# A change to a kernel

A Trainium2 kernel in raw Bass for eight cores. Each change is traced through the code before it is run; then its result is given, and at the end why.

## The inputs

The reference program's inputs, by name, type and shape, before any split over the cores:

~~~text
L0_attn_x: float32 [8, 2048, 1024]
L0_attn_fwd_a_logit: float32 [1024]
L0_attn_fwd_Wx: float32 [1024, 1024]
L0_attn_fwd_bx: float32 [1024]
L0_attn_fwd_Wgx: float32 [1024, 1024]
L0_attn_fwd_bgx: float32 [1024]
L0_attn_fwd_Wga: float32 [1024, 1024]
L0_attn_fwd_bga: float32 [1024]
L0_attn_fwd_Wo: float32 [1024, 1024]
L0_attn_fwd_bo: float32 [1024]
L0_attn_bwd_a_logit: float32 [1024]
L0_attn_bwd_Wx: float32 [1024, 1024]
L0_attn_bwd_bx: float32 [1024]
L0_attn_bwd_Wgx: float32 [1024, 1024]
L0_attn_bwd_bgx: float32 [1024]
L0_attn_bwd_Wga: float32 [1024, 1024]
L0_attn_bwd_bga: float32 [1024]
L0_attn_bwd_Wo: float32 [1024, 1024]
L0_attn_bwd_bo: float32 [1024]
L0_attn_ld_W: float32 [1024, 1024]
L0_attn_ld_b: float32 [1024]
L0_ffn_weights: float32 [1024, 1024]
L0_ffn_scale: float32 [1024]
L0_ffn_bias: float32 [1024]
~~~

## The kernel

This version passes the check below. Lines that stand in the diff are not repeated here, as marked.

~~~python
import numpy as np
import concourse.bass as bass
import concourse.mybir as mybir
from concourse.bass_utils import run_bass_kernel_spmd
F32 = mybir.dt.float32
BF16 = mybir.dt.bfloat16
AF = mybir.ActivationFunctionType
ALU = mybir.AluOpType
D = 1024
# ... lines 10 to 105 stand in the diff
    s_gelu = sem("s_gelu")
    s_p2 = sem("s_p2")
    s_xb = sem("s_xb")
    s_gx = sem("s_gx")
    s_ga = sem("s_ga")
    s_sig = sem("s_sig")
    s_a = sem("s_a")
    s_asq = sem("s_asq")
    s_t = sem("s_t")
# ... lines 115 to 188 stand in the diff
        for oc in range(CH):
            e.wait_ge(d_wx[oc], 16)
            e.dma_start(A4.ap()[:, 8192 + oc * 1024: 8192 + (oc + 1) * 1024], slab("Wxb", oc)
                        ).then_inc(d_wx[8 + oc], 16)
        for n in range(16):
            o = n % CH
            names = ("Wgxf", "Wgaf") if n < 8 else ("Wgxb", "Wgab")
            if n >= 2:
                e.wait_ge(s_gx, n - 1)
            e.dma_start(slab_ap[n % 2], slab(names[0], o)).then_inc(d_slab[n % 2], 16)
# ... lines 199 to 230 stand in the diff
            e.wait_ge(d_wx[n], 16)
            for k in range(CH):
# ... lines 233 to 239 stand in the diff
        for n in range(16):
            xb = A2 if n < CH else A3
            for g in range(2):
                if n == 0:
                    e.wait_ge(s_xb, 15 + g)
                else:
                    e.wait_ge(s_sig, 2 * (n - 1) + g + 1)
# ... lines 247 to 384 stand in the diff
        for i in range(2 * CH):
            c, hh = i // 2, i % 2
            e.wait_ge(d_xp[i % 8], 16 * (i // 8 + 1))
# ... lines 388 to 523 stand in the diff
        e.wait_ge(s_dvec, 1)
        e.tensor_scalar_mul(dvec_sb[:, 16:24], dvec_sb[:, 16:24], 0.5).then_inc(s_dvec, 1)
# ... lines 526 to 531 stand in the diff
            e.wait_ge(s_sig, 2 * n + 2)
            if n >= 2:
                e.wait_ge(s_scan, n - 1)
            e.tensor_single_scalar(ab_ap[p], ga_ap[p], dvec_sb[:, 8 * d + o: 8 * d + o + 1], ALU.mult
                                   ).then_inc(s_a, 1)
            e.tensor_mul(gx_ap[p], gx_ap[p], (A2 if d == 0 else A3).ap()[:, o * 2048:(o + 1) * 2048]
                         ).then_inc(s_gxx, 1)
            e.wait_ge(s_gxx, n + 1)
            e.wait_ge(s_t, n + 1)
            e.tensor_mul(gx_ap[p], gx_ap[p], tb_ap[p]).then_inc(s_xin, 1)
            e.wait_ge(s_xin, n + 1)
            hv = (A1 if d == 0 else A2).ap()[:, o * 2048:(o + 1) * 2048]
            if d == 0:
                e.tensor_tensor_scan(hv, ab_ap[p], gx_ap[p], 0.0, ALU.mult, ALU.add).then_inc(s_scan, 1)
# ... lines 546 to 655 stand in the diff
            tensor_program(e)
        @block.vector
        def _(e):
            vector_program(e)
        @block.scalar
        def _(e):
            scalar_program(e)
        @block.sync
        def _(e):
            sync_program(e)
        @block.gpsimd
        def _(e):
            gpsimd_program(e)
    nc.finalize()
    return nc
_NC_CACHE = {}
def _blocked(w):
    return np.ascontiguousarray(
        w.reshape(8, 128, 8, 128).transpose(1, 2, 0, 3).reshape(128, 8192))
def kernel(L0_attn_x, L0_attn_fwd_a_logit, L0_attn_fwd_Wx, L0_attn_fwd_bx,
           L0_attn_fwd_Wgx, L0_attn_fwd_bgx, L0_attn_fwd_Wga, L0_attn_fwd_bga,
           L0_attn_fwd_Wo, L0_attn_fwd_bo, L0_attn_bwd_a_logit, L0_attn_bwd_Wx,
           L0_attn_bwd_bx, L0_attn_bwd_Wgx, L0_attn_bwd_bgx, L0_attn_bwd_Wga,
           L0_attn_bwd_bga, L0_attn_bwd_Wo, L0_attn_bwd_bo, L0_attn_ld_W,
           L0_attn_ld_b, L0_ffn_weights, L0_ffn_scale, L0_ffn_bias):
    x = np.asarray(L0_attn_x, dtype=np.float32)
    assert x.shape == (B, S, D)
    if "nc" not in _NC_CACHE:
        _NC_CACHE["nc"] = build_program()
    nc = _NC_CACHE["nc"]
    wmap = {
        "Wxf": _blocked(np.asarray(L0_attn_fwd_Wx, np.float32)),
        "Wxb": _blocked(np.asarray(L0_attn_bwd_Wx, np.float32)),
        "Wgxf": _blocked(np.asarray(L0_attn_fwd_Wgx, np.float32)),
        "Wgxb": _blocked(np.asarray(L0_attn_bwd_Wgx, np.float32)),
        "Wgaf": _blocked(np.asarray(L0_attn_fwd_Wga, np.float32)),
        "Wgab": _blocked(np.asarray(L0_attn_bwd_Wga, np.float32)),
        "Wof": _blocked(np.asarray(L0_attn_fwd_Wo, np.float32)),
        "Wob": _blocked(np.asarray(L0_attn_bwd_Wo, np.float32)),
        "Wld": _blocked(np.asarray(L0_attn_ld_W, np.float32)),
        "Wffn": _blocked(np.ascontiguousarray(np.asarray(L0_ffn_weights, np.float32).T)),
    }
    vecs = np.zeros((128, 8 * len(VEC_NAMES)), np.float32)
    vv = {
        "af": L0_attn_fwd_a_logit, "ab": L0_attn_bwd_a_logit,
        "bxf": L0_attn_fwd_bx, "bxb": L0_attn_bwd_bx,
        "bgxf": L0_attn_fwd_bgx, "bgxb": L0_attn_bwd_bgx,
        "bgaf": L0_attn_fwd_bga, "bgab": L0_attn_bwd_bga,
        "bof": L0_attn_fwd_bo, "bob": L0_attn_bwd_bo,
        "ldb": L0_attn_ld_b, "fsc": L0_ffn_scale, "fbi": L0_ffn_bias,
    }
    for nm, v in vv.items():
# ... lines 708 to 718 stand in the diff
~~~

## The check

Each version is built for the chip and then run in the instruction-level simulator with its race detector on. The run must end, and the outputs must be finite and agree with the reference within bounds. A version can fail by a data race, a semaphore race, a deadlock, NaN or inf, wrong values, a read of memory that it has not written, or a refusal by the build. The simulator fills memory that was never written with NaN and refuses most reads of bytes that still belong to an earlier tile. The race detector takes semaphore waits and drains, with what follows from them, as order. Queue order serves between TensorE's matmuls and transposes, except in the row-tile case below; on another engine it does not order a compute instruction's write after an earlier compute instruction's read, whatever the distance. It also counts as data races, when nothing orders them, two engines on one PSUM bank and 32-partition quadrant, reads included; two matmuls from different row tiles of one tiling mode into one bank and quadrant; and two Pool instructions in which different Q7 cores both read or both write the same 16 partitions, the cores being counted from each operand's start partition. A wait on an engine's compute instruction covers its earlier compute instructions. Most reads of SBUF or PSUM bytes last written under another tensor's name are refused, padding included.

## Change 1, to the kernel above

~~~diff
--- before.py
+++ after.py
@@ -10,96 +10,92 @@
 S = 2048
 B = 8
 CH = 8
-HF = S // 2
 NT = 4
 EPS = 1e-5
 VEC_NAMES = ["af", "ab", "bxf", "bxb", "bgxf", "bgxb", "bgaf", "bgab",
              "bof", "bob", "ldb", "fsc", "fbi"]
 VCOL = {n: i * 8 for i, n in enumerate(VEC_NAMES)}
 W_NAMES = ["Wxf", "Wxb", "Wgxf", "Wgxb", "Wgaf", "Wgab", "Wof", "Wob", "Wld", "Wffn"]
+TAIL = [("WO", 0), ("LD", 0), ("WO", 1), ("FF", 0), ("LD", 1), ("WO", 2),
+        ("FF", 1), ("LD", 2), ("WO", 3), ("LD", 3), ("FF", 2), ("FF", 3)]
+NORMS = [st for st in TAIL if st[0] != "WO"]
+LN_OF = {st: i for i, st in enumerate(NORMS)}
 def build_program():
     nc = bass.Bass("TRN2", target_bir_lowering=False)
-    x_hbm = nc.dram_tensor("x", [D, S], F32, kind="ExternalInput")
+    x_hbm = nc.dram_tensor("x", [128, 4 * 4096], F32, kind="ExternalInput")
     w_hbm = {}
     for wn in W_NAMES:
         w_hbm[wn] = nc.dram_tensor(wn, [128, CH * D], F32, kind="ExternalInput")
     vecs_hbm = nc.dram_tensor("vecs", [128, 8 * len(VEC_NAMES)], F32, kind="ExternalInput")
-    out_hbm = nc.dram_tensor("out", [D, S], F32, kind="ExternalOutput")
+    out_hbm = nc.dram_tensor("out", [128, 4 * 4096], F32, kind="ExternalOutput")
     A1 = nc.alloc_sbuf_tensor("A1", [128, 16384], BF16)
     A2 = nc.alloc_sbuf_tensor("A2", [128, 16384], BF16)
     A3 = nc.alloc_sbuf_tensor("A3", [128, 16384], BF16)
     A4 = nc.alloc_sbuf_tensor("A4", [128, 16384], BF16)
-    A5 = nc.alloc_sbuf_tensor("A5", [128, 26624], BF16)
+    A5 = nc.alloc_sbuf_tensor("A5", [128, 16384], BF16)
+    SL = nc.alloc_sbuf_tensor("SL", [128, 4096], BF16)
+    WO = nc.alloc_sbuf_tensor("WO", [128, 16384], BF16)
+    sq_sb = nc.alloc_sbuf_tensor("sq_sb", [128, 3 * 512], BF16)
+    c_sb = nc.alloc_sbuf_tensor("c_sb", [128, 2 * 512], F32)
     vecs_sb = nc.alloc_sbuf_tensor("vecs_sb", [128, 8 * len(VEC_NAMES)], F32)
     dvec_sb = nc.alloc_sbuf_tensor("dvec_sb", [128, 48], F32)
-    ones_sb = nc.alloc_sbuf_tensor("ones_sb", [128, 1], BF16)
-    onesf_sb = nc.alloc_sbuf_tensor("onesf_sb", [1, 128], F32)
-    onesb_sb = nc.alloc_sbuf_tensor("onesb_sb", [1, 128], BF16)
-    srbf = nc.alloc_sbuf_tensor("srbf", [1, 4096], BF16)
-    srows = nc.alloc_sbuf_tensor("srows", [1, 4112], F32)
-    psA = nc.alloc_psum_tensor("psA", [128, 2048], F32)
-    psB = nc.alloc_psum_tensor("psB", [128, 2048], F32)
-    ps_half = [psA, psB]
+    ones_sb = nc.alloc_sbuf_tensor("ones_sb", [128, 128], BF16)
+    ps = nc.alloc_psum_tensor("ps", [128, 4096], F32)
     def f32v(arena, byte_off, n):
         return arena.ap()[:, byte_off // 2: byte_off // 2 + 2 * n].bitcast(F32)
-    R1, R2, R3, R4, R5, R6 = 0, 16384, 24576, 32768, 36864, 45056
     def vcol(nm, o):
         return vecs_sb[:, VCOL[nm] + o: VCOL[nm] + o + 1]
-    def ps_ap(slot, lo, hi):
-        base = (slot % 2) * 1024
-        return ps_half[slot // 2].ap()[:, base + lo: base + hi]
-    def bc_ap(slot):
-        return bass.AP(ps_half[slot // 2], (slot % 2) * 1024, [[2048, 128], [0, 2], [1, 1024]])
+    def bank(b, n=1):
+        return ps.ap()[:, b * 512:(b + n) * 512]
+    def bank_twice(b):
+        return bass.AP(ps, b * 512, [[4096, 128], [0, 2], [1, 512]])
     def wtile(base_ap, o, k):
         return base_ap[:, o * 1024 + k * 128: o * 1024 + (k + 1) * 128]
     def slab(wn, o):
         return w_hbm[wn].ap()[:, o * 1024:(o + 1) * 1024]
-    eps_ap = srows.ap()[0:1, 4096:4097]
-    xp_ap = ([f32v(A5, R1 + 4096 * i, 1024) for i in range(4)] +
-             [f32v(A5, R3, 1024), f32v(A5, R3 + 4096, 1024),
-              f32v(A5, R5, 1024), f32v(A5, R5 + 4096, 1024)])
-    A4f = A4.ap().bitcast(F32)
-    gx_ap = [A4f[:, 0:2048], f32v(A5, R1, 2048)]
-    ga_ap = [A4f[:, 2048:4096], f32v(A5, R1 + 8192, 2048)]
-    ab_ap = [A4f[:, 4096:6144], f32v(A5, R3, 2048)]
-    tb_ap = [A4f[:, 6144:8192], f32v(A5, R5, 2048)]
-    slab_ap = [A5.ap()[:, 8192 + i * 1024: 8192 + (i + 1) * 1024] for i in range(4)]
-    wob_ap = slab_ap
-    wof_ap = [A5.ap()[:, R6 // 2 + i * 1024: R6 // 2 + (i + 1) * 1024] for i in range(4)]
-    wt_ap = [f32v(A5, R6, 1024), f32v(A5, R6 + 4096, 1024)]
-    xc_ap = [f32v(A5, R1 + 4096 * i, 1024) for i in range(4)]
-    u_ap = [f32v(A5, R3, 1024), f32v(A5, R3 + 4096, 1024)]
-    rsq_ap = [A5.ap()[:, R4 // 2: R4 // 2 + 1024], A5.ap()[:, R4 // 2 + 1024: R4 // 2 + 2048]]
-    x1bf = A2.ap()
-    rsq6_ap = [x1bf[:, 8192 + k * 1024: 8192 + (k + 1) * 1024] for k in range(CH)]
-    rsq8_ap = [A4.ap()[:, k * 1024:(k + 1) * 1024] for k in range(CH)]
-    r2bf_ap = [A5.ap()[:, R1 // 2 + k * 1024: R1 // 2 + (k + 1) * 1024] for k in range(CH)]
-    r2f = [A3.ap().bitcast(F32), A1.ap().bitcast(F32)]
-    out_ap = [f32v(A5, R5, 1024), f32v(A5, R5 + 4096, 1024)]
-    out3 = f32v(A5, R5, 2048).rearrange("p (c t) -> p c t", c=2)
-    ln2u3 = f32v(A5, R6, 2048).rearrange("p (c t) -> p c t", c=2)
-    srow = [srows.ap()[0:1, i * 1024:(i + 1) * 1024] for i in range(4)]
-    hi_ap = [srbf.ap()[0:1, 0:1024], srbf.ap()[0:1, 2048:3072]]
-    lo_ap = [srbf.ap()[0:1, 1024:2048], srbf.ap()[0:1, 3072:4096]]
-    albe_ap = [f32v(A5, R2, 1024), f32v(A5, R2 + 4096, 1024)]
-    def albe_bc(i):
-        return albe_ap[i].unsqueeze(1).to_broadcast((128, 2, 1024))
-    def r1view(h):
-        return A1.ap()[:, h * 8192:(h + 1) * 8192]
-    def x1view(h):
-        return A2.ap()[:, h * 8192:(h + 1) * 8192]
+    def pair(ap2):
+        return ap2.rearrange("p (c t) -> p c t", c=2)
+    eps_ap = dvec_sb[:, 40:41]
+    xp_ap = [f32v(A5, 4096 * i, 1024) for i in range(8)]
+    gx_ap = [f32v(A4, 0, 2048), f32v(A5, 0, 2048)]
+    ga_ap = [f32v(A4, 8192, 2048), f32v(A5, 8192, 2048)]
+    ab_ap = [f32v(A4, 16384, 2048), f32v(A5, 16384, 2048)]
+    tb_ap = [f32v(A4, 24576, 2048), f32v(A5, 24576, 2048)]
+    slab_ap = [SL.ap()[:, i * 1024:(i + 1) * 1024] for i in range(4)]
+    wt_ap = [f32v(SL, 0, 1024), f32v(SL, 4096, 1024)]
+    wof, wob = WO.ap()[:, 0:8192], WO.ap()[:, 8192:16384]
+    wld, wsg = A3.ap()[:, 0:8192], A3.ap()[:, 8192:16384]
+    def xq(q, k, n=1):
+        return f32v(A4, (q % 2) * 16384 + k * 2048, 512 * n)
+    def g2(k):
+        return A5.ap()[:, k * 512:(k + 1) * 512]
+    def r1(q, k, n=1):
+        base = A5.ap()[:, 4096:8192] if q < 3 else A2.ap()[:, 0:4096]
+        return base[:, k * 512:(k + n) * 512]
+    def r2(q, k, n=1):
+        return f32v(A5, 16384 + k * 2048, 512 * n) if q < 3 else f32v(A1, k * 2048, 512 * n)
+    def sq1(i):
+        return sq_sb.ap()[:, (i % 3) * 512:(i % 3 + 1) * 512]
+    def sq2(i):
+        return SL.ap()[:, (i % 4) * 512:(i % 4 + 1) * 512]
+    def r2b(i):
+        return SL.ap()[:, 2048 + (i % 4) * 512: 2048 + (i % 4 + 1) * 512]
+    def cv(ln):
+        return c_sb.ap()[:, (ln % 2) * 512:(ln % 2 + 1) * 512]
+    def cv_twice(ln):
+        return cv(ln).unsqueeze(1).to_broadcast((128, 2, 512))
+    def mean_bank(st):
+        return 4 if st[0] == "LD" else 6
     sem = nc.alloc_semaphore
     d_vecs = sem("d_vecs")
     d_xp = [sem(f"d_xp{i}") for i in range(8)]
     d_wx = [sem(f"d_wx{i}") for i in range(16)]
     d_slab = [sem(f"d_slab{i}") for i in range(4)]
-    d_wof = [sem(f"d_wof{i}") for i in range(4)]
-    d_wob = [sem(f"d_wob{i}") for i in range(4)]
+    d_wo = [sem(f"d_wo{i}") for i in range(16)]
     d_wld = [sem(f"d_wld{i}") for i in range(8)]
     d_wt = [sem(f"d_wt{i}") for i in range(2)]
-    d_xc = [sem(f"d_xc{i}") for i in range(4)]
-    d_out = [sem(f"d_out{i}") for i in range(2)]
-    d_last = [sem(f"d_last{i}") for i in range(8)]
+    d_xq = [sem(f"d_xq{i}") for i in range(4)]
+    d_out = [sem(f"d_out{i}") for i in range(4)]
     s_const = sem("s_const")
     s_ae = sem("s_ae")
     s_dvec = sem("s_dvec")
@@ -115,74 +111,67 @@
     s_gxx = sem("s_gxx")
     s_xin = sem("s_xin")
     s_scan = sem("s_scan")
-    s_wof = sem("s_wof")
-    s_wob = sem("s_wob")
+    s_sgn = sem("s_sgn")
+    s_wo = sem("s_wo")
     s_u = sem("s_u")
     s_g2 = sem("s_g2")
+    s_xx = sem("s_xx")
     s_ld = sem("s_ld")
-    s_xx = sem("s_xx")
     s_r1 = sem("s_r1")
-    s_sq = sem("s_sq")
+    s_sq1 = sem("s_sq1")
     s_st = sem("s_st")
-    s_sgn = sem("s_sgn")
     s_msq = sem("s_msq")
-    s_nmean = sem("s_nmean")
     s_var = sem("s_var")
     s_lnv = sem("s_lnv")
     s_rstd = sem("s_rstd")
-    s_hi = sem("s_hi")
-    s_lo = sem("s_lo")
-    s_bc = sem("s_bc")
-    s_albe = sem("s_albe")
-    s_be = sem("s_be")
-    s_ap = sem("s_ap")
+    s_d1 = sem("s_d1")
     s_x1 = sem("s_x1")
     s_ff = sem("s_ff")
     s_rl = sem("s_rl")
-    s_rl2 = sem("s_rl2")
     s_r2 = sem("s_r2")
     s_r2b = sem("s_r2b")
+    s_sq2 = sem("s_sq2")
+    s_d2 = sem("s_d2")
     s_o = sem("s_o")
+    def store(e, q, pk):
+        e.wait_ge(s_o, 4 * q + pk + 1)
+        e.dma_start(out_hbm.ap()[:, q * 4096 + pk * 1024: q * 4096 + (pk + 1) * 1024], r2(q, 2 * pk, 2)
+                    ).then_inc(d_out[pk], 16)
     def sync_program(e):
         e.dma_start(vecs_sb[:], vecs_hbm.ap()).then_inc(d_vecs, 16)
         for i in range(0, 2 * CH, 2):
-            c, hh = i // 2, i % 2
             if i >= 8:
                 e.wait_ge(s_gelu, i - 7)
-            e.dma_start(xp_ap[i % 8], x_hbm.ap()[c * 128:(c + 1) * 128, hh * 1024:(hh + 1) * 1024]
-                        ).then_inc(d_xp[i % 8], 16)
-        for n in range(2 * CH):
-            o, h = n % CH, n // CH
-            if n < 3:
-                e.wait_ge(s_scan, 16)
-            else:
-                e.wait_ge(s_u, max(n - 3, 1))
-            e.dma_start(xc_ap[n % 4], x_hbm.ap()[o * 128:(o + 1) * 128, h * HF:(h + 1) * HF]
-                        ).then_inc(d_xc[n % 4], 16)
-        for n in range(2 * CH):
-            o, h = n % CH, n // CH
-            if n < 4:
-                e.wait_ge(s_u, 13 + n)
-            else:
-                e.wait_ge(s_xx, n - 3)
-            e.dma_start(xc_ap[n % 4], x_hbm.ap()[o * 128:(o + 1) * 128, h * HF:(h + 1) * HF]
-                        ).then_inc(d_xc[n % 4], 16)
-            oc = n - 3
-            if 0 <= oc < CH:
+            load_xp(e, i)
+        e.wait_ge(s_scan, 15)
+        for q in range(2):
+            load_xq(e, q)
+            for oc in range(4 * q, 4 * q + 4):
                 if oc < 2:
-                    e.wait_ge(s_wof, 14 + 2 * oc)
+                    e.wait_ge(s_gx, 16)
+                    e.wait_ge(s_ga, 16)
                 else:
                     e.wait_ge(s_sgn, oc - 1)
                 e.dma_start(wt_ap[oc % 2], slab("Wffn", oc)).then_inc(d_wt[oc % 2], 16)
+        e.wait_ge(s_r1, 8)
+        load_xq(e, 2)
         for pk in range(4):
-            e.wait_ge(s_o, pk + 1)
-            k = 2 * pk
-            e.dma_start(out_hbm.ap()[k * 128:(k + 1) * 128, 0:HF], out_ap[0]).then_inc(d_out[0], 16)
-        for pk in range(4):
-            e.wait_ge(s_o, 4 + pk + 1)
-            k = 2 * pk + 1
-            e.dma_start(out_hbm.ap()[k * 128:(k + 1) * 128, HF:S],
-                        r2f[0][:, k * 1024:(k + 1) * 1024]).then_inc(d_last[k], 16)
+            store(e, 0, pk)
+        e.wait_ge(s_r1, 16)
+        load_xq(e, 3)
+        for q in range(1, 3):
+            for pk in range(4):
+                store(e, q, pk)
+        for pk in range(0, 4, 2):
+            store(e, 3, pk)
+    def load_xp(e, i):
+        c, hh = i // 2, i % 2
+        src = x_hbm.ap().rearrange("p (q k t) -> p q k t", q=4, k=8)[:, 2 * hh:2 * hh + 2, c, :]
+        e.dma_start(xp_ap[i % 8].rearrange("p (q t) -> p q t", q=2), src).then_inc(d_xp[i % 8], 16)
+    def load_xq(e, q):
+        for a in range(2):
+            e.dma_start(xq(q, 4 * a, 4), x_hbm.ap()[:, q * 4096 + a * 2048: q * 4096 + (a + 1) * 2048]
+                        ).then_inc(d_xq[2 * (q % 2) + a], 16)
     def gpsimd_program(e):
         for oc in range(CH):
             e.dma_start(A4.ap()[:, oc * 1024:(oc + 1) * 1024], slab("Wxf", oc)).then_inc(d_wx[oc], 16)
@@ -199,32 +188,22 @@
             if n >= 2:
                 e.wait_ge(s_ga, n - 1)
             e.dma_start(slab_ap[2 + n % 2], slab(names[1], o)).then_inc(d_slab[2 + n % 2], 16)
-        for m in range(4):
-            q = m % 2
-            for j in range(4):
-                if m > 0:
-                    e.wait_ge(s_wof, 4 * (m - 1) + j + 1)
-                e.dma_start(wof_ap[j], slab("Wof", q * 4 + j)).then_inc(d_wof[j], 16)
-            for j in range(4):
-                if m == 0:
-                    e.wait_ge(s_gx if j < 2 else s_ga, 15 + j % 2)
-                else:
-                    e.wait_ge(s_wob, 4 * (m - 1) + j + 1)
-                e.dma_start(wob_ap[j], slab("Wob", q * 4 + j)).then_inc(d_wob[j], 16)
-            if m < 2:
-                for j in range(4):
-                    oc = m * 4 + j
-                    if oc == 0:
-                        e.wait_ge(s_scan, 15)
-                    e.dma_start(A4.ap()[:, oc * 1024:(oc + 1) * 1024], slab("Wld", oc)).then_inc(d_wld[oc], 16)
-        for pk in range(4):
-            e.wait_ge(s_o, pk + 1)
-            k = 2 * pk + 1
-            e.dma_start(out_hbm.ap()[k * 128:(k + 1) * 128, 0:HF], out_ap[1]).then_inc(d_out[1], 16)
+            e.dma_start(WO.ap()[:, n * 1024:(n + 1) * 1024], slab("Wof" if n < 8 else "Wob", o)
+                        ).then_inc(d_wo[n], 16)
+        e.wait_ge(s_ga, 16)
+        e.wait_ge(s_gxx, 16)
+        for oc in range(CH):
+            e.dma_start(wtile_slab(wld, oc), slab("Wld", oc)).then_inc(d_wld[oc], 16)
+        for q in range(4):
+            for k in range(CH):
+                e.wait_ge(s_u, 8 * q + k + 1)
+                e.tensor_scalar(xq(q, k), xq(q, k), 2.0, vcol("ldb", k), ALU.mult, ALU.add).then_inc(s_xx, 1)
+    def wtile_slab(base, oc):
+        return base[:, oc * 1024:(oc + 1) * 1024]
     def tensor_program(e):
         for n in range(16):
             d, o = n // CH, n % CH
-            ps = ps_half[n % 2]
+            b0 = 4 * (n % 2)
             wv = A4.ap()[:, 8192 * d: 8192 * (d + 1)]
             if n >= 2:
                 e.wait_ge(s_xb, n - 1)
@@ -233,7 +212,7 @@
                 for t in range(NT):
                     if n == 0 and t % 2 == 0:
                         e.wait_ge(s_gelu, 2 * k + t // 2 + 1)
-                    mm = e.matmul(ps.ap()[:, t * 512:(t + 1) * 512], wtile(wv, o, k),
+                    mm = e.matmul(bank(b0 + t), wtile(wv, o, k),
                                   A1.ap()[:, k * 2048 + t * 512: k * 2048 + (t + 1) * 512],
                                   start=k == 0, stop=k == CH - 1)
             mm.then_inc(s_p2, 1)
@@ -247,138 +226,89 @@
                 e.wait_ge(d_slab[2 * g + n % 2], 16 * (n // 2 + 1))
                 for k in range(CH):
                     for t in range(NT):
-                        mm = e.matmul(ps_half[g].ap()[:, t * 512:(t + 1) * 512],
-                                      slab_ap[2 * g + n % 2][:, k * 128:(k + 1) * 128],
+                        mm = e.matmul(bank(4 * g + t), slab_ap[2 * g + n % 2][:, k * 128:(k + 1) * 128],
                                       xb.ap()[:, k * 2048 + t * 512: k * 2048 + (t + 1) * 512],
                                       start=k == 0, stop=k == CH - 1)
                 mm.then_inc(s_ga if g else s_gx, 1)
+        def stats(st, o):
+            ln, q = LN_OF[st], st[1]
+            if o == 0 and ln >= 2:
+                prev = [s for s in NORMS[:ln] if s[0] == st[0]][-1]
+                e.wait_ge(s_d1 if st[0] == "LD" else s_d2, 4 * (prev[1] + 1))
+            mb = mean_bank(st)
+            if st[0] == "LD":
+                e.wait_ge(s_r1, 8 * q + o + 1)
+                e.matmul(bank(mb), ones_sb.ap(), r1(q, o), start=o == 0, stop=o == CH - 1)
+                e.wait_ge(s_sq1, 8 * q + o + 1)
+                e.matmul(bank(mb + 1), ones_sb.ap(), sq1(8 * q + o), start=o == 0, stop=o == CH - 1
+                         ).then_inc(s_st, 1)
+            else:
+                e.wait_ge(s_r2b, 8 * q + o + 1)
+                e.matmul(bank(mb), ones_sb.ap(), r2b(8 * q + o), start=o == 0, stop=o == CH - 1)
+                e.wait_ge(s_sq2, 8 * q + o + 1)
+                e.matmul(bank(mb + 1), ones_sb.ap(), sq2(8 * q + o), start=o == 0, stop=o == CH - 1
+                         ).then_inc(s_st, 1)
+        def hcol(arena, q, k):
+            return arena.ap()[:, k * 2048 + q * 512: k * 2048 + (q + 1) * 512]
+        def bank_free(i, o):
+            st, po = (TAIL[i], o - 4) if o >= 4 else (TAIL[i - 1], o + 4)
+            done = {"WO": s_g2, "LD": s_r1, "FF": s_rl}[st[0]]
+            e.wait_ge(done, 8 * st[1] + po + 1)
         e.wait_ge(s_scan, 8)
-        for m in range(4):
-            h, q = m // 2, m % 2
-            for j in range(4):
-                if m == 0:
-                    e.wait_ge(s_sig, 31 + j // 2)
+        for o in range(CH):
+            e.wait_ge(s_sig, 31 + o // 4)
+            e.wait_ge(d_wo[o], 16)
+            for k in range(CH):
+                e.matmul(bank(o), wtile(wof, o, k), hcol(A1, 0, k), start=k == 0, stop=False)
+        for o in range(CH):
+            e.wait_ge(d_wo[8 + o], 16)
+            for k in range(CH):
+                if o == 0:
+                    e.wait_ge(s_scan, 8 + k + 1)
+                mm = e.matmul(bank(o), wtile(wob, o, k), hcol(A2, 0, k), start=False, stop=k == CH - 1)
+            mm.then_inc(s_wo, 1)
+        e.wait_ge(s_const, 1)
+        for i in range(1, len(TAIL)):
+            st = TAIL[i]
+            kind, q = st
+            before = TAIL[i - 1]
+            for o in range(CH):
+                if i == 1 and o < 4:
+                    e.wait_ge(s_g2, o + 5)
                 else:
-                    e.wait_ge(s_u, 4 * (m - 1) + j + 1)
-                e.wait_ge(d_wof[j], 16 * (m + 1))
-                for k in range(CH):
-                    for t in range(2):
-                        mm = e.matmul(ps_ap(j, t * 512, (t + 1) * 512), wof_ap[j][:, k * 128:(k + 1) * 128],
-                                      A1.ap()[:, k * 2048 + h * HF + t * 512: k * 2048 + h * HF + (t + 1) * 512],
-                                      start=k == 0, stop=False)
-                mm.then_inc(s_wof, 1)
-            for j in range(4):
-                e.wait_ge(d_wob[j], 16 * (m + 1))
-                for k in range(CH):
-                    if m == 0 and j == 0:
-                        e.wait_ge(s_scan, 8 + k + 1)
-                    for t in range(2):
-                        mm = e.matmul(ps_ap(j, t * 512, (t + 1) * 512), wob_ap[j][:, k * 128:(k + 1) * 128],
-                                      A2.ap()[:, k * 2048 + h * HF + t * 512: k * 2048 + h * HF + (t + 1) * 512],
-                                      start=False, stop=k == CH - 1)
-                mm.then_inc(s_wob, 1)
-        def sums(src, slot, k, sem_inc):
-            for t in range(2):
-                mm = e.matmul(ps_ap(slot, t * 512, (t + 1) * 512)[0:1, :], ones_sb.ap()[:],
-                              src[:, t * 512:(t + 1) * 512], start=k == 0, stop=k == CH - 1)
-            if sem_inc:
-                mm.then_inc(s_st, 1)
-        def ld_block(n):
-            h, o = n // CH, n % CH
-            if n < 2:
-                e.wait_ge(s_u, 13 + n)
-            else:
-                e.wait_ge(s_r1, n - 1)
-            if h == 0:
-                e.wait_ge(d_wld[o], 16)
-            if o == 0:
-                e.wait_ge(s_g2, 8 * (h + 1))
-            for k in range(CH):
-                for t in range(2):
-                    mm = e.matmul(ps_ap(o % 2, t * 512, (t + 1) * 512), wtile(A4.ap()[:, 0:8192], o, k),
-                                  A3.ap()[:, k * 2048 + h * HF + t * 512: k * 2048 + h * HF + (t + 1) * 512],
-                                  start=k == 0, stop=k == CH - 1)
-            mm.then_inc(s_ld, 1)
-        def stats1(h, o):
-            if o == 0 and h == 0:
-                e.wait_ge(s_const, 4)
-                e.wait_ge(s_u, 16)
-            if o == 0 and h == 1:
-                e.wait_ge(s_albe, 2)
-            e.wait_ge(s_r1, h * CH + o + 1)
-            sums(r1view(h)[:, o * 1024:(o + 1) * 1024], 2, o, False)
-            e.wait_ge(s_sq, h * CH + o + 1)
-            sums(rsq_ap[o % 2] if h == 0 else rsq6_ap[o], 3, o, True)
-        def bcast(t, i):
-            e.wait_ge(s_hi, 2 * t + i + 1)
-            for c in range(2):
-                e.matmul(ps_ap(2 + i, c * 512, (c + 1) * 512), onesb_sb.ap()[:],
-                         hi_ap[i][:, c * 512:(c + 1) * 512], start=True, stop=False)
-            e.wait_ge(s_lo, 2 * t + i + 1)
-            for c in range(2):
-                mm = e.matmul(ps_ap(2 + i, c * 512, (c + 1) * 512), onesb_sb.ap()[:],
-                              lo_ap[i][:, c * 512:(c + 1) * 512], start=False, stop=True)
-            mm.then_inc(s_bc, 1)
-        def bcast32(r, slot):
-            for c in range(2):
-                mm = e.matmul(ps_ap(slot, c * 512, (c + 1) * 512), onesf_sb.ap()[:],
-                              srow[r][:, c * 512:(c + 1) * 512], start=True, stop=True)
-            mm.then_inc(s_bc, 1)
-        for o in range(CH):
-            ld_block(o)
-            if o >= 2:
-                stats1(0, o - 2)
-        stats1(0, 6)
-        stats1(0, 7)
-        for o in range(CH):
-            ld_block(8 + o)
-            if o == 1:
-                bcast(0, 0)
-            if o == 2:
-                bcast(0, 1)
-            if o >= 4:
-                stats1(1, 2 * (o - 4))
-                stats1(1, 2 * (o - 4) + 1)
-        for h in range(2):
-            for o in range(CH):
-                n = h * CH + o
-                if n < 2:
-                    e.wait_ge(s_r1, 15 + n)
-                    e.wait_ge(s_sgn, 8)
+                    bank_free(i, o)
+                if kind == "WO":
+                    for k in range(CH):
+                        e.matmul(bank(o % 4), wtile(wof, o, k), hcol(A1, q, k), start=k == 0, stop=False)
+                    for k in range(CH):
+                        mm = e.matmul(bank(o % 4), wtile(wob, o, k), hcol(A2, q, k), start=False,
+                                      stop=k == CH - 1)
+                    mm.then_inc(s_wo, 1)
+                elif kind == "LD":
+                    if q == 0:
+                        e.wait_ge(d_wld[o], 16)
+                    for k in range(CH):
+                        if o == 0:
+                            e.wait_ge(s_g2, 8 * q + k + 1)
+                        mm = e.matmul(bank(o % 4), wtile(wld, o, k), g2(k), start=k == 0, stop=k == CH - 1)
+                    mm.then_inc(s_ld, 1)
                 else:
-                    e.wait_ge(s_rl, n - 1)
-                for k in range(CH):
-                    if o == 0 and k % 2 == 0:
-                        e.wait_ge(s_x1, 4 * h + k // 2 + 1)
-                    for t in range(2):
-                        mm = e.matmul(ps_ap(o % 2, t * 512, (t + 1) * 512), wtile(A4.ap()[:, 8192:16384], o, k),
-                                      x1view(h)[:, k * 1024 + t * 512: k * 1024 + (t + 1) * 512],
-                                      start=k == 0, stop=k == CH - 1)
-                mm.then_inc(s_ff, 1)
-                if o == 0:
-                    bcast(1 + h, 0)
-                    bcast(1 + h, 1)
-                if o >= 6:
-                    if o == 6:
-                        e.wait_ge(s_albe, 2 * (h + 2))
-                    e.wait_ge(s_r2b, h * CH + o - 6 + 1)
-                    sums(r2bf_ap[o - 6], 2, o - 6, False)
-            for k in range(2, CH):
-                e.wait_ge(s_r2b, h * CH + k + 1)
-                sums(r2bf_ap[k], 2, k, False)
-            for k in range(CH):
-                e.wait_ge(s_sq, 16 + h * CH + k + 1)
-                sums(rsq8_ap[k], 3, k, True)
-        e.wait_ge(s_rstd, 4)
-        bcast32(3, 2)
-        e.wait_ge(s_be, 4)
-        bcast32(2, 3)
+                    if q == 0:
+                        e.wait_ge(s_sgn, o + 1)
+                    for k in range(CH):
+                        if o == 0 and k % 2 == 0:
+                            e.wait_ge(s_x1, 4 * q + k // 2 + 1)
+                        mm = e.matmul(bank(o % 4), wtile(wsg, o, k), r1(q, k), start=k == 0, stop=k == CH - 1)
+                    mm.then_inc(s_ff, 1)
+                if o < 2 and before[0] != "WO":
+                    stats(before, 6 + o)
+                if o >= 2 and kind != "WO":
+                    stats(st, o - 2)
+        stats(TAIL[-1], 6)
+        stats(TAIL[-1], 7)
     def scalar_program(e):
-        for i in range(1, 2 * CH, 2):
-            if i < 8:
-                c, hh = i // 2, i % 2
-                e.dma_start(xp_ap[i], x_hbm.ap()[c * 128:(c + 1) * 128, hh * 1024:(hh + 1) * 1024]
-                            ).then_inc(d_xp[i], 16)
+        for i in range(1, CH, 2):
+            load_xp(e, i)
         e.wait_ge(d_vecs, 16)
         e.activation(dvec_sb[:, 0:8], vecs_sb[:, VCOL["af"]:VCOL["af"] + 8], AF.Sigmoid).then_inc(s_ae, 1)
         e.activation(dvec_sb[:, 8:16], vecs_sb[:, VCOL["ab"]:VCOL["ab"] + 8], AF.Sigmoid).then_inc(s_ae, 1)
@@ -388,136 +318,91 @@
             e.activation(A1.ap()[:, c * 2048 + hh * 1024: c * 2048 + (hh + 1) * 1024],
                          xp_ap[i % 8], AF.Gelu_apprx_tanh).then_inc(s_gelu, 1)
             if i + 8 < 2 * CH and i % 2 == 1:
-                j = i + 8
                 e.wait_ge(s_gelu, i + 1)
-                e.dma_start(xp_ap[j % 8], x_hbm.ap()[(j // 2) * 128:(j // 2 + 1) * 128, 1024:2048]
-                            ).then_inc(d_xp[j % 8], 16)
+                load_xp(e, i + 8)
         for n in range(16):
             o = n % CH
             e.wait_ge(s_p2, n + 1)
-            e.activation((A2 if n < CH else A3).ap()[:, o * 2048:(o + 1) * 2048], ps_half[n % 2].ap()[:],
+            e.activation((A2 if n < CH else A3).ap()[:, o * 2048:(o + 1) * 2048], bank(4 * (n % 2), 4),
                          AF.Identity, bias=vcol("bxf" if n < CH else "bxb", o)).then_inc(s_xb, 1)
         for n in range(16):
             o, p = n % CH, n % 2
             e.wait_ge(s_gx, n + 1)
             if n >= 2:
                 e.wait_ge(s_scan, n - 1)
-            e.activation(gx_ap[p], psA.ap()[:], AF.Sigmoid, bias=vcol("bgxf" if n < CH else "bgxb", o)
+            e.activation(gx_ap[p], bank(0, 4), AF.Sigmoid, bias=vcol("bgxf" if n < CH else "bgxb", o)
                          ).then_inc(s_sig, 1)
             e.wait_ge(s_ga, n + 1)
-            e.activation(ga_ap[p], psB.ap()[:], AF.Sigmoid, bias=vcol("bgaf" if n < CH else "bgab", o)
+            e.activation(ga_ap[p], bank(4, 4), AF.Sigmoid, bias=vcol("bgaf" if n < CH else "bgab", o)
                          ).then_inc(s_sig, 1)
             e.wait_ge(s_a, n + 1)
             e.activation(tb_ap[p], ab_ap[p], AF.Square).then_inc(s_asq, 1)
             e.wait_ge(s_asq, n + 1)
             e.activation(tb_ap[p], tb_ap[p], AF.Sqrt, bias=1.0, scale=-1.0).then_inc(s_t, 1)
-        for n in range(16):
-            o, h = n % CH, n // CH
-            e.wait_ge(s_u, n + 1)
-            e.activation(A3.ap()[:, o * 2048 + h * HF: o * 2048 + (h + 1) * HF], u_ap[n % 2],
-                         AF.Gelu_apprx_tanh, bias=dvec_sb[:, 16 + o:17 + o]).then_inc(s_g2, 1)
-        def twice_x(n):
-            if n < 2:
-                e.wait_ge(s_g2, 15 + n)
-            else:
-                e.wait_ge(s_r1, n - 1)
-            e.wait_ge(d_xc[n % 4], 16 * (4 + n // 4 + 1))
-            e.activation(u_ap[n % 2], xc_ap[n % 4], AF.Copy, scale=2.0).then_inc(s_xx, 1)
-        def moments(t):
-            s1ps = ps_ap(2, 0, 1024)[0:1, :]
-            e.wait_ge(s_st, 8 * (t + 1))
-            if t > 0:
-                e.wait_ge(s_lo, 2 * t)
-            e.activation(srow[2], s1ps, AF.Square, scale=1.0 / float(np.sqrt(D))).then_inc(s_msq, 1)
-            e.activation(srow[0], s1ps, AF.Identity, scale=-1.0 / D).then_inc(s_nmean, 1)
-        def log_var(t):
-            e.wait_ge(s_var, t + 1)
-            e.activation(srow[1], srow[2], AF.Ln, bias=eps_ap, scale=1.0 / D).then_inc(s_lnv, 1)
-        def rstd(t):
-            e.wait_ge(s_lnv, t + 1)
-            e.activation(srow[3], srow[1], AF.Exp, scale=-0.5).then_inc(s_rstd, 1)
-        def high(t, i):
-            if t > 0:
-                e.wait_ge(s_bc, 2 * t)
-            if i == 0:
-                e.wait_ge(s_rstd, t + 1)
-            else:
-                e.wait_ge(s_be, t + 1)
-            e.activation(hi_ap[i], srow[3 if i == 0 else 2], AF.Identity).then_inc(s_hi, 1)
-        def spread(t, i):
-            if t == 2:
-                e.wait_ge(s_x1, 8)
-            e.wait_ge(s_bc, 2 * t + i + 1)
-            e.activation(albe_ap[i], ps_ap(2 + i, 0, 1024), AF.Identity).then_inc(s_albe, 1)
-        def chain(t):
-            moments(t)
-            log_var(t)
-            rstd(t)
-            high(t, 0)
-            spread(t, 0)
-            high(t, 1)
-            spread(t, 1)
-        def square1(h, o):
-            e.wait_ge(s_r1, h * CH + o + 1)
-            if h == 0 and o >= 2:
-                e.wait_ge(s_st, o - 1)
-            e.activation(rsq_ap[o % 2] if h == 0 else rsq6_ap[o], r1view(h)[:, o * 1024:(o + 1) * 1024],
-                         AF.Square).then_inc(s_sq, 1)
-        for o in range(CH):
-            twice_x(o)
-            square1(0, o)
-        moments(0)
-        log_var(0)
-        twice_x(8)
-        rstd(0)
-        high(0, 0)
-        e.wait_ge(s_wob, 16)
-        spread(0, 0)
-        twice_x(9)
-        high(0, 1)
-        spread(0, 1)
-        twice_x(10)
-        square1(1, 0)
-        for o in range(3, CH):
-            twice_x(8 + o)
-            square1(1, o - 2)
-        square1(1, 6)
-        square1(1, 7)
-        for h in range(2):
-            chain(1 + h)
+        def gelu_u(q, o):
+            e.wait_ge(s_u, 8 * q + o + 1)
+            e.activation(g2(o), bank(o if q == 0 else o % 4), AF.Gelu_apprx_tanh, bias=dvec_sb[:, 16 + o:17 + o]
+                         ).then_inc(s_g2, 1)
+        def square1(q, o):
+            i = 8 * q + o
+            e.wait_ge(s_r1, i + 1)
+            if i >= 3:
+                j = i - 3
+                e.wait_ge(s_st, 8 * LN_OF[("LD", j // 8)] + j % 8 + 1)
+            e.activation(sq1(i), r1(q, o), AF.Square).then_inc(s_sq1, 1)
+        def relu(q, o):
+            e.wait_ge(s_ff, 8 * q + o + 1)
+            if 1 <= q < 3 and o % 2 == 0:
+                e.wait_ge(d_out[o // 2], 16 * q)
+            e.activation(r2(q, o), bank(o % 4), AF.Relu, bias=dvec_sb[:, 32 + o:33 + o],
+                         scale=dvec_sb[:, 24 + o:25 + o]).then_inc(s_rl, 1)
+        def square2(q, o):
+            i = 8 * q + o
+            e.wait_ge(s_r2, i + 1)
+            if i >= 4:
+                j = i - 4
+                e.wait_ge(s_st, 8 * LN_OF[("FF", j // 8)] + j % 8 + 1)
+            e.activation(sq2(i), r2(q, o), AF.Square, bias=dvec_sb[:, 41:42]).then_inc(s_sq2, 1)
+        def mean_squared(st):
+            ln = LN_OF[st]
+            e.wait_ge(s_st, 8 * ln + 8)
+            if ln >= 2:
+                prev = NORMS[ln - 2]
+                e.wait_ge(s_x1 if prev[0] == "LD" else s_o, 4 * prev[1] + 4)
+            e.activation(cv(ln), bank(mean_bank(st)), AF.Square).then_inc(s_msq, 1)
+        def rstd(st):
+            ln = LN_OF[st]
+            e.wait_ge(s_var, ln + 1)
+            e.activation(cv(ln), cv(ln), AF.Ln).then_inc(s_lnv, 1)
+            e.wait_ge(s_lnv, ln + 1)
+            e.activation(cv(ln), cv(ln), AF.Exp, scale=-0.5).then_inc(s_rstd, 1)
+        for i, st in enumerate(TAIL):
+            kind, q = st
+            before = TAIL[i - 1]
             for o in range(CH):
-                n = h * CH + o
-                e.wait_ge(s_ff, n + 1)
-                if n < 2:
-                    e.wait_ge(s_r1, 15 + n)
+                if kind == "WO":
+                    gelu_u(q, o)
+                elif kind == "LD":
+                    square1(q, o)
                 else:
-                    e.wait_ge(s_r2, n - 1)
-                e.activation(u_ap[o % 2], ps_ap(o % 2, 0, 1024), AF.Relu, bias=dvec_sb[:, 32 + o:33 + o],
-                             scale=dvec_sb[:, 24 + o:25 + o]).then_inc(s_rl, 1)
-                e.wait_ge(s_rl, n + 1)
-                e.activation(u_ap[o % 2], u_ap[o % 2], AF.Relu, bias=dvec_sb[:, 40:41], scale=-1.0
-                             ).then_inc(s_rl2, 1)
-                for k in ([o - 2] if 2 <= o < 7 else [5, 6, 7] if o == 7 else []):
-                    e.wait_ge(s_r2b, h * CH + k + 1)
-                    e.activation(rsq8_ap[k], r2bf_ap[k], AF.Square).then_inc(s_sq, 1)
-        moments(3)
-        log_var(3)
-        rstd(3)
+                    relu(q, o)
+                    if o > 0:
+                        square2(q, o - 1)
+                if o == 1 and i > 0 and before[0] != "WO":
+                    mean_squared(before)
+                if o == 2 and i > 0 and before[0] != "WO":
+                    rstd(before)
+            if kind == "FF":
+                square2(q, 7)
+        mean_squared(TAIL[-1])
+        rstd(TAIL[-1])
+        for pk in range(1, 4, 2):
+            store(e, 3, pk)
         for pk in range(4):
-            e.wait_ge(s_o, 4 + pk + 1)
-            k = 2 * pk
-            e.dma_start(out_hbm.ap()[k * 128:(k + 1) * 128, HF:S],
-                        r2f[0][:, k * 1024:(k + 1) * 1024]).then_inc(d_last[k], 16)
-        for i in range(2):
-            e.wait_ge(d_out[i], 64)
-        for k in range(CH):
-            e.wait_ge(d_last[k], 16)
+            e.wait_ge(d_out[pk], 64)
     def vector_program(e):
-        e.memset(eps_ap, EPS)
-        e.memset(ones_sb[:], 1.0).then_inc(s_const, 1)
-        e.memset(onesf_sb[:], 1.0).then_inc(s_const, 1)
-        e.memset(onesb_sb[:], 1.0).then_inc(s_const, 1)
-        e.memset(dvec_sb[:, 40:41], 200.0).then_inc(s_const, 1)
+        e.memset(ones_sb[:], 1.0 / D).then_inc(s_const, 1)
+        e.memset(dvec_sb[:, 41:42], -100.0).then_inc(s_const, 1)
         e.wait_ge(d_vecs, 16)
         e.tensor_add(dvec_sb[:, 16:24], vecs_sb[:, VCOL["bof"]:VCOL["bof"] + 8],
                      vecs_sb[:, VCOL["bob"]:VCOL["bob"] + 8]).then_inc(s_dvec, 1)
@@ -526,6 +411,7 @@
         e.tensor_scalar_mul(dvec_sb[:, 24:32], vecs_sb[:, VCOL["fsc"]:VCOL["fsc"] + 8], 2.0).then_inc(s_dvec, 1)
         e.tensor_scalar_add(dvec_sb[:, 32:40], vecs_sb[:, VCOL["fbi"]:VCOL["fbi"] + 8], 100.0).then_inc(s_dvec, 1)
         e.wait_ge(s_dvec, 4)
+        e.wait_ge(s_const, 2)
         e.wait_ge(s_ae, 2)
         for n in range(16):
             d, o, p = n // CH, n % CH, n % 2
@@ -546,110 +432,83 @@
             else:
                 e.tensor_tensor_scan(hv[:, ::-1], ab_ap[p][:, ::-1], gx_ap[p][:, ::-1], 0.0,
                                      ALU.mult, ALU.add).then_inc(s_scan, 1)
-        e.wait_ge(s_scan, 16)
-        for n in range(16):
-            e.wait_ge(s_wob, n + 1)
-            e.wait_ge(d_xc[n % 4], 16 * (n // 4 + 1))
-            if n >= 2:
-                e.wait_ge(s_g2, n - 1)
-            e.scalar_tensor_tensor(u_ap[n % 2], ps_ap(n % 4, 0, 1024), 0.5, xc_ap[n % 4], ALU.mult, ALU.add
-                                   ).then_inc(s_u, 1)
-        def res1(n):
-            h, o = n // CH, n % CH
-            e.wait_ge(s_ld, n + 1)
-            e.wait_ge(s_xx, n + 1)
-            e.scalar_tensor_tensor(r1view(h)[:, o * 1024:(o + 1) * 1024], ps_ap(o % 2, 0, 1024),
-                                   vcol("ldb", o), u_ap[o % 2], ALU.add, ALU.add).then_inc(s_r1, 1)
-        def variance(t):
-            e.wait_ge(s_msq, t + 1)
-            e.tensor_sub(srow[2], ps_ap(3, 0, 1024)[0:1, :], srow[2]).then_inc(s_var, 1)
-        def low(t, i):
-            e.wait_ge(s_hi, 2 * t + i + 1)
-            e.tensor_sub(lo_ap[i], srow[3 if i == 0 else 2], hi_ap[i]).then_inc(s_lo, 1)
-        def shift(t):
-            e.wait_ge(s_rstd, t + 1)
-            e.wait_ge(s_var, t + 1)
-            e.tensor_mul(srow[2], srow[0], srow[3]).then_inc(s_be, 1)
-        def low_shift(t):
-            e.wait_ge(s_be, t + 1)
-            low(t, 1)
-        def apply1(h, pk):
-            lo, hi = h * 8192 + pk * 2048, h * 8192 + (pk + 1) * 2048
-            r1v = A1.ap()[:, lo:hi].rearrange("p (c t) -> p c t", c=2)
-            x1v = A2.ap()[:, lo:hi].rearrange("p (c t) -> p c t", c=2)
-            e.wait_ge(s_albe, 2 * h + 1)
-            if pk == 0:
-                e.wait_ge(s_r1, 8 * (h + 1))
-            e.tensor_tensor(x1v, r1v, albe_bc(0), ALU.mult).then_inc(s_ap, 1)
-            e.wait_ge(s_ap, 4 * h + pk + 1)
-            e.wait_ge(s_albe, 2 * h + 2)
-            e.tensor_tensor(x1v, x1v, albe_bc(1), ALU.add).then_inc(s_x1, 1)
-        def apply2(pk):
-            e.wait_ge(s_albe, 5)
-            if pk > 0:
-                e.wait_ge(s_o, pk)
-            r2v = r2f[0][:, pk * 2048:(pk + 1) * 2048].rearrange("p (c t) -> p c t", c=2)
-            e.tensor_tensor(ln2u3, r2v, albe_bc(0), ALU.mult).then_inc(s_ap, 1)
-            e.wait_ge(s_ap, 8 + pk + 1)
-            e.wait_ge(s_albe, 6)
-            if pk > 0:
-                e.wait_ge(d_out[0], 16 * pk)
-                e.wait_ge(d_out[1], 16 * pk)
-            e.tensor_tensor(out3, ln2u3, albe_bc(1), ALU.add).then_inc(s_o, 1)
-        for o in range(CH):
-            e.wait_ge(d_wt[o % 2], 16 * (o // 2 + 1))
-            e.tensor_scalar(A4.ap()[:, 8192 + o * 1024: 8192 + (o + 1) * 1024], wt_ap[o % 2], 0.0, 0.5,
-                            ALU.is_ge, ALU.subtract).then_inc(s_sgn, 1)
-            res1(o)
-        variance(0)
-        res1(8)
-        low(0, 0)
-        shift(0)
-        res1(9)
-        low_shift(0)
-        apply1(0, 0)
-        res1(10)
-        apply1(0, 1)
-        apply1(0, 2)
-        res1(11)
-        apply1(0, 3)
-        for n in range(12, 16):
-            res1(n)
-        for h in range(2):
-            variance(1 + h)
-            low(1 + h, 0)
-            shift(1 + h)
-            low_shift(1 + h)
+        def mix(q, o):
+            e.wait_ge(s_wo, 8 * q + o + 1)
+            if o % 4 == 0:
+                e.wait_ge(d_xq[2 * (q % 2) + o // 4], 16 * (q // 2 + 1))
+            b = bank(o if q == 0 else o % 4)
+            e.scalar_tensor_tensor(b, b, 0.5, xq(q, o), ALU.mult, ALU.add).then_inc(s_u, 1)
+        def sign(oc):
+            e.wait_ge(d_wt[oc % 2], 16 * (oc // 2 + 1))
+            e.tensor_scalar(wtile_slab(wsg, oc), wt_ap[oc % 2], 0.0, 0.5, ALU.is_ge, ALU.subtract
+                            ).then_inc(s_sgn, 1)
+        def res1(q, o):
+            e.wait_ge(s_ld, 8 * q + o + 1)
+            e.wait_ge(s_xx, 8 * q + o + 1)
+            e.tensor_tensor(r1(q, o), bank(o % 4), xq(q, o), ALU.add).then_inc(s_r1, 1)
+        def res2(q, o):
+            i = 8 * q + o
+            e.wait_ge(s_rl, i + 1)
+            e.scalar_tensor_tensor(r2(q, o), r2(q, o), 200.0, r1(q, o), ALU.min, ALU.add).then_inc(s_r2, 1)
+            e.wait_ge(s_r2, i + 1)
+            if i >= 4:
+                j = i - 4
+                e.wait_ge(s_st, 8 * LN_OF[("FF", j // 8)] + j % 8 + 1)
+            e.tensor_scalar_add(r2b(i), r2(q, o), -100.0).then_inc(s_r2b, 1)
+        def variance(st):
+            ln = LN_OF[st]
+            e.wait_ge(s_msq, ln + 1)
+            e.scalar_tensor_tensor(cv(ln), bank(mean_bank(st) + 1), EPS, cv(ln), ALU.add, ALU.subtract
+                                   ).then_inc(s_var, 1)
+        def centre(st, pk):
+            kind, q = st
+            if kind == "LD":
+                e.wait_ge(s_st, 8 * LN_OF[st] + 8)
+                v = pair(r1(q, 2 * pk, 2))
+                e.tensor_tensor(v, v, bank_twice(4), ALU.subtract).then_inc(s_d1, 1)
+            else:
+                e.wait_ge(s_sq2, 8 * q + 8)
+                v = pair(r2(q, 2 * pk, 2))
+                e.scalar_tensor_tensor(v, v, -100.0, bank_twice(6), ALU.add, ALU.subtract).then_inc(s_d2, 1)
+        def scale(st, pk):
+            kind, q = st
+            ln = LN_OF[st]
+            e.wait_ge(s_rstd, ln + 1)
+            if kind == "LD":
+                e.wait_ge(s_d1, 4 * q + pk + 1)
+                v = pair(r1(q, 2 * pk, 2))
+                e.tensor_tensor(v, v, cv_twice(ln), ALU.mult).then_inc(s_x1, 1)
+            else:
+                e.wait_ge(s_d2, 4 * q + pk + 1)
+                v = pair(r2(q, 2 * pk, 2))
+                e.tensor_tensor(v, v, cv_twice(ln), ALU.mult).then_inc(s_o, 1)
+        def norm_step(st, j):
+            if j == 0:
+                variance(st)
+            elif j == 1:
+                centre(st, 0)
+                centre(st, 1)
+            elif j == 2:
+                centre(st, 2)
+                centre(st, 3)
+            elif j <= 6:
+                scale(st, j - 3)
+        for i, st in enumerate(TAIL):
+            kind, q = st
+            before = TAIL[i - 1] if i > 0 else ("WO", 0)
             for o in range(CH):
-                n = h * CH + o
-                if o % 2 == 0:
-                    if h == 0:
-                        apply1(1, o // 2)
-                    else:
-                        apply2(o // 2)
-                e.wait_ge(s_rl2, n + 1)
-                if n == 8:
-                    e.wait_ge(s_x1, 8)
-                e.scalar_tensor_tensor(r2f[h][:, o * 1024:(o + 1) * 1024], u_ap[o % 2], -1.0,
-                                       x1view(h)[:, o * 1024:(o + 1) * 1024], ALU.mult, ALU.add
-                                       ).then_inc(s_r2, 1)
-                e.wait_ge(s_r2, n + 1)
-                if n == 0:
-                    e.wait_ge(s_xx, 16)
-                if n == 8:
-                    e.wait_ge(s_st, 24)
-                e.tensor_copy(r2bf_ap[o], r2f[h][:, o * 1024:(o + 1) * 1024]).then_inc(s_r2b, 1)
-        variance(3)
-        shift(3)
-        for pk in range(4):
-            dst = r2f[0][:, pk * 2048:(pk + 1) * 2048].rearrange("p (c t) -> p c t", c=2)
-            r2v = r2f[1][:, pk * 2048:(pk + 1) * 2048].rearrange("p (c t) -> p c t", c=2)
-            e.wait_ge(s_bc, 7)
-            e.wait_ge(s_o, 4)
-            e.tensor_tensor(dst, r2v, bc_ap(2), ALU.mult).then_inc(s_ap, 1)
-            e.wait_ge(s_ap, 12 + pk + 1)
-            e.wait_ge(s_bc, 8)
-            e.tensor_tensor(dst, dst, bc_ap(3), ALU.add).then_inc(s_o, 1)
+                if kind == "WO":
+                    mix(q, o)
+                    if q == 0:
+                        sign(o)
+                elif kind == "LD":
+                    res1(q, o)
+                else:
+                    res2(q, o)
+                if o >= 1 and before[0] != "WO":
+                    norm_step(before, o - 1)
+        for j in range(7):
+            norm_step(TAIL[-1], j)
     with nc.Block() as block:
         @block.tensor
         def _(e):
@@ -708,11 +567,12 @@
         vecs[:, VCOL[nm]:VCOL[nm] + 8] = np.asarray(v, np.float32).reshape(8, 128).T
     in_maps = []
     for b in range(B):
-        m = {"x": np.ascontiguousarray(x[b].T), "vecs": vecs}
+        m = {"x": np.ascontiguousarray(x[b].reshape(4, 512, 8, 128).transpose(3, 0, 2, 1).reshape(128, 16384)),
+             "vecs": vecs}
         m.update(wmap)
         in_maps.append(m)
     res = run_bass_kernel_spmd(nc, in_maps, core_ids=list(range(B)))
     out = np.empty((B, S, D), np.float32)
     for b in range(B):
-        out[b] = np.asarray(res.results[b]["out"]).T
+        out[b] = np.asarray(res.results[b]["out"]).reshape(128, 4, 8, 512).transpose(1, 3, 2, 0).reshape(S, D)
     return out
~~~

### Trace

1. Hunks in order.
- Setup: new TAIL, NORMS and LN_OF tables; x and out become [128, 16384]; SBUF is re-laid (A5 shrinks; SL, WO, sq_sb, c_sb are new; ones_sb is 128 wide); one PSUM tensor `ps` of eight banks; new views and semaphores.
- Sync: `load_xp`, `load_xq`, `store`, with waits on s_scan, s_r1, s_o.
- Pool: WO and wld weight loads, then a `tensor_scalar` over xq on s_u.
- Tensor: a TAIL loop with `stats` and `bank_free`.
- Scalar: gelu, square, relu, rstd interleaved per stage.
- Vector: mix, sign, res1, res2 and `norm_step` interleaved per stage.
- Host: x and out are reshaped.

2. Space, in bytes per partition. A1 to A5 take 5 × 32768 = 163840; SL 8192; WO 32768; sq_sb 3072; c_sb 4096; vecs 416; dvec 192; ones 256. The sum is 212832. The Trainium skill's SBUF page gives about 208 KiB usable, so almost nothing remains. Builder constants are not printed, so a small refusal risk stays. PSUM is 16 KiB, exactly all of it.

3. Are the reused arenas free? `load_xq` waits `s_scan, 15`, which is the scan of n=14, the last user of the A4 set (p=0). wld overwrites A3 after `s_ga` 16 and `s_gxx` 16, so both the PE and DVE reads are over. wt_ap lies in SL and waits s_gx 16 and s_ga 16 for oc<2, then `s_sgn, oc - 1`. r2b(0) is a DVE write into wt_ap[1], read by sign(7) on DVE. DVE had waited s_ld 5, which PE issued after s_r1 1, a DVE increment later than sign(7). That orders it.

4. PSUM banks at the first trip. WO 0 fills banks 0 to 7, with `start=k == 0` once per bank. At i=1, o=2, the first `stats` writes banks 4 and 5 after PE has waited `s_g2, o + 5` = 7, so gelu has left banks 0 to 6. Later, `bank_free` names s_g2, s_r1 or s_rl, each the last reader of bank o%4. No same-bank overlap appears.

5. Operands. `mix` has one PSUM tensor input and an fp32 PSUM output; `variance` and `centre` also have one PSUM input each. Pool's `tensor_scalar` touches only xq and vecs in SBUF. The casting loads are on gpsimd, as the skill's DMA page requires. All legal.

6. s_st numbering: is it in LN order? PE issues stats 0..5 of a stage at its own o=2..7 and stats 6, 7 at o=0, 1 of the next stage. LN: LD0=0, FF0=1, LD1=2, FF1=3, LD2=4, LD3=5, FF2=6, FF3=7. The counts advance in that order, so `8 * LN + o + 1` is right.

7. Ring buffers. square1 at i waits stats of i-3; PE issues those at its o-1. res2 at i waits stats of i-4, issued at o-2, which needs square2 of o-4, done by ACT at o-3. Those close within a stage. cv reuse waits for the norm two back: ln=5 waits s_o 8, ln=7 waits s_x1 16.

8. r1 and r2 single buffers. r1(1) overwrites r1(0) after s_ld 9, which follows all FF0 matmuls on PE; DVE's own res2 reads were waited through s_r2. relu for q=1 waits `d_out[o // 2], 16`. q=3 moves to A1 and A2, whose last PE reads are in WO 3, before LD 3 and FF 3. In order.

9. Mean-bank reuse: `if o == 0 and ln >= 2` waits s_d1 or s_d2 at `4 * (prev[1] + 1)`. Where does the earlier norm's `centre` run on DVE relative to this wait?
- LD1 (i=4): needs s_d1 4. The LD0 centres ran in WO 1 (i=2). Met.
- FF1 (i=6): needs s_d2 4; the FF0 centres ran in LD1. Met.
- LD2 needs s_d1 8, from WO 2. LD3 (i=9) needs s_d1 12, from WO 3. Met.
- FF2 (i=10): needs s_d2 8; FF1 was centred in LD2. Met.
- FF3 (i=11): prev is ("FF", 2), so it needs s_d2 12. FF2 is the stage immediately before, so its centres run inside FF3 itself.

10. FF3 by hand. PE at o=0: matmul, s_ff 25, stats(FF2, 6). At o=1: s_ff 26, stats(FF2, 7), s_st 56. At o=2: s_ff 27, then `stats(st, o - 2)` = stats(FF3, 0), which stops at s_d2 >= 12. s_ff 28, for o=3, is behind that wait in PE's queue.
DVE calls res2 before norm_step in each trip. o=1: res2(3,1), then `norm_step(before, 0)`, variance. o=2: res2(3,2), then j=1, centre 0 and 1; s_d2 goes 8 to 10. o=3: res2(3,3) first, `e.wait_ge(s_rl, i + 1)` with i=27, so 28. Centre 2 and 3 (j=2), giving 11 and 12, come only after it.
ACT: relu(3,3) waits `s_ff, 8 * q + o + 1` = 28 before raising s_rl to 28.

11. The cycle: PE waits for s_d2 12 from DVE; DVE waits for s_rl 28 from ACT; ACT waits for s_ff 28 from PE. Could another increment supply it? `s_d2` is incremented only in `centre` for FF, four per stage: 4 + 4 + 2 = 10 at this point. s_ff comes only from PE's FF matmuls. Nothing else breaks the cycle, and it does not depend on timing.

12. Do the other engines reach this point? Sync waits s_r1 8, then s_o 1..4 (raised in LD1), then s_r1 16, then loads q=3, needed at WO 3. It then stores q=1, needed by relu(2, ·), from FF1's norm in LD2. No earlier stall. Pool only follows s_u.

13. Weighing: one certain fault, the three-engine cycle in FF3, on every schedule. Ahead of it stands only the slight chance of a space refusal with almost nothing left. No unordered access was found before the stall. The forecast is that the run stops with PE at stats(FF3, 0), ACT at relu(3,3) and DVE at res2(3,3).

Verdict before the run: it deadlocks (chance of passing: 3 in 100).

### Result

The version deadlocked.

~~~text
DeadlockException: Deadlock detected!
simulate(): machine quiescent with 5 timeline(s) still parked — deadlock:
  Core 0: DVE waits for ACT, ACT waits for PE, PE waits for DVE.
  Core 0: DVE is stuck at I-3772 (EventSemaphore, just before kernel.py:452): s_rl (Sem194) is 27 and must be >= 28. ACT I-4399 (Activation, kernel.py:357) would add 1, but comes 1 instruction after I-4398, where ACT is stuck; 4 more instructions would add to it.
  Core 0: ACT is stuck at I-4398 (EventSemaphore, just before kernel.py:357): s_ff (Sem193) is 27 and must be >= 28. PE I-3099 (Matmult, kernel.py:301) would add 1, but comes 13 instructions after I-3086, where PE is stuck; 4 more instructions would add to it.
  Core 0: PE is stuck at I-3086 (EventSemaphore, just before kernel.py:247): s_d2 (Sem198) is 10 and must be >= 12. DVE I-3778 (TensorScalarPtr, kernel.py:472) would add 1, but comes 6 instructions after I-3772, where DVE is stuck; 5 more instructions would add to it.
  Core 0: SP is stuck at I-4501 (EventSemaphore, just before kernel.py:138): s_o (Sem199) is 8 and must be >= 9. DVE I-3788 (TensorTensor, kernel.py:484) would add 1, but comes 16 instructions after I-3772, where DVE is stuck; 7 more instructions would add to it.
  Core 0: PL is stuck at I-4703 (EventSemaphore, just after kernel.py:200): barrier_Pool_Activation_PE_DVE_SP_gather (Sem96) is 0 and must be >= 4. ACT I-4694 (Drain) would add 1, but comes 44 instructions after I-4398, where ACT is stuck; 3 more instructions would add to it.
~~~

## Trying a fix

Steps 10 and 11 found this cycle: DVE parks in `res2(3, 3)` with `s_rl` 27, ACT in `relu(3, 3)` with `s_ff` 27, and PE in `stats(st, 0)` of FF 3 with `s_d2` 10. The repair must raise `s_d2` to 12 before `res2(3, 3)`.

~~~diff
--- before.py
+++ after.py
@@ -489,8 +489,7 @@
                 centre(st, 0)
                 centre(st, 1)
-            elif j == 2:
                 centre(st, 2)
                 centre(st, 3)
-            elif j <= 6:
+            elif 3 <= j <= 6:
                 scale(st, j - 3)
         for i, st in enumerate(TAIL):
~~~

All four centres now run at DVE's o=2. Before them `res2(3, 2)` needs `s_ff` 27 and `s_st` 55, both of which PE raises before its wait, so `s_d2` reaches 12. `variance` still comes first, keeping ACT's and DVE's reads of the mean bank ordered and both banks read before PE rewrites them. Step j=2 becomes empty and scales keep their places. Space was no obstacle, since the failing run reached the simulator. The remaining risk is a wrong value or race behind the deadlock. Chance of passing: 88 in 100.

The patched version passed the check.

The run confirms that the stall is gone and that the outputs agree; it was not run on a chip. The patch cures the fault: no wait is dropped or weakened, and PE still waits for the centres before it rewrites the mean bank. It gives up the spread of the centres over two trips in the seven norms that run inside a later stage, though only FF 2's norm needed it; FF 3's norm runs after the last stage, where its order does not change. Raising `s_d2` to 12 before `res2(3, 3)` was one way and not the only one: the cycle would also open if PE issued the matmuls that raise `s_ff` to 28 ahead of its wait. The code shows no other place to mend.

## Why change 1 failed

The rule, from the code and the message: each engine meets its waits in program order, so a wait is met only if the count that it asks for can be reached without work that stands, on any engine, behind something that the waiting engine issues later.

Before the change PE waited `s_albe, 2 * (h + 2)` ahead of the second layer norm's sums. ACT raised that count in `chain(1 + h)`, ahead of that half's relus, so it needed no later `s_ff`.

A chip would hang too: the Trainium skill's page on debugging hangs lists unsatisfiable semaphore waits as a cause (not run).

The trace in hindsight. Steps 9 to 11 decided it, and they hold: FF 3 is the only stage whose mean bank last held the mean of the stage directly before it. The doubt in step 2, almost nothing left of about 208 KiB, is settled for this build, since the program was built and simulated. Step 12's claim of no earlier stall is borne out: SP waits for the first store of q=2, and Pool for the final barrier. Step 13's reading that no unordered access came before the stall agrees with the patched version, which passed with the race detector on.

To carry over. When a software-pipelined stage order is written as a list, check every wait of one stage for something that an earlier stage used, such as an accumulator bank: if the wait can be met only by work interleaved into the waiting stage itself, follow each engine's queue to see whether that work sits behind the wait.
